# A change to a kernel

A Trainium2 kernel in Tile for eight cores. Each change is traced through the code before it is run; then its result is given, and at the end why.

## The inputs

From the reference program:

~~~python
kernel_name = 'mk_adaln_d1_jaxref_r8_604416'
~~~

The reference program's inputs, by name, type and shape, before any split over the cores:

~~~text
L0_attn_x: bfloat16 [32, 256, 128]
L0_attn_w_qkv: bfloat16 [384, 128]
L0_attn_b_qkv: bfloat16 [384]
L0_attn_w1_write: bfloat16 [64, 128]
L0_attn_w2_write: bfloat16 [64, 128]
L0_attn_w1_read: bfloat16 [64, 128]
L0_attn_w2_read: bfloat16 [64, 128]
L0_attn_w_out: bfloat16 [128, 128]
L0_attn_b_out: bfloat16 [128]
L0_attn_decay_logits: bfloat16 [16]
L0_attn_bias_scale: bfloat16 [16]
L0_ffn_Wg: bfloat16 [128, 8]
L0_ffn_W1: bfloat16 [8, 128, 256]
L0_ffn_W2: bfloat16 [8, 128, 256]
L0_ffn_W3: bfloat16 [8, 256, 128]
L0_c: bfloat16 [32, 128]
L0_wmod: bfloat16 [128, 768]
~~~

## The kernel

This version passes the check below.

~~~python
from concourse import mybir
import concourse.bass as bass
A = mybir.AluOpType
AF = mybir.ActivationFunctionType
AX = mybir.AxisListType
F = mybir.dt.float32
BF = mybir.dt.bfloat16
HF = mybir.dt.float16
SH = ("core_a", "core_b", "hbm")
def input_shard_spec():
    return {"L0_attn_x": (SH, None, None), "L0_c": (SH, None)}
def bcast(ap, axis, n):
    ap = ap.unsqueeze(axis)
    shape = list(ap.shape)
    shape[axis] = n
    return ap.to_broadcast(shape)
def kernel(tc, ins, outs):
    nc = tc.nc
    V, S, G, T = nc.vector, nc.scalar, nc.gpsimd, nc.tensor
    NB = 4
    x_d = ins["L0_attn_x"]
    out_v = outs[0].rearrange("(r b) (p n) d -> b p r (n d)", r=8, n=2)
    from contextlib import ExitStack
    with ExitStack() as es:
        cp = es.enter_context(tc.sbuf_pool(name="const", bufs=1))
        wk = es.enter_context(tc.sbuf_pool(name="work", bufs=2))
        big = es.enter_context(tc.sbuf_pool(name="big", bufs=3))
        dr = es.enter_context(tc.tile_pool(name="dram", bufs=1, space=bass.MemoryType.DRAM))
        x = cp.tile([128, NB, 2, 128], BF, name="x")
        def load_x(eng, b0, b1):
            eng.dma_start(out=x[:, b0:b1].rearrange("p b n d -> p b (n d)"), in_=x_d[b0:b1].rearrange("b (p n) d -> p b (n d)", n=2))
        c_sb = cp.tile([4, 128], BF, name="c_sb")
        wmod = cp.tile([128, 768], BF, name="wmod")
        wraw = cp.tile([128, 5, 128], BF, name="wraw")
        load_x(nc.sync, 0, 1)
        S.dma_start(out=c_sb[:], in_=ins["L0_c"][:, :])
        S.dma_start(out=wmod[:], in_=ins["L0_wmod"][:, :])
        S.preload_act_table_set("natural_log_exp_and_others")
        G.dma_start(out=wraw[:, 0:3, :], in_=ins["L0_attn_w_qkv"].rearrange("(s p) d -> p s d", p=128))
        for i, nm in enumerate(["w1_read", "w2_read", "w1_write", "w2_write"]):
            nc.sync.dma_start(out=wraw[64 * (i % 2):64 * (i % 2) + 64, 3 + i // 2, :], in_=ins["L0_attn_" + nm][:, :])
        bq = cp.tile([128, 384], BF, name="bq")
        V.memset(bq[:], 0.0)
        nc.sync.dma_start(out=bq[0:1, :], in_=ins["L0_attn_b_qkv"][:].unsqueeze(0))
        dl = cp.tile([128, 2, 16], BF, name="dl")
        nc.sync.dma_start(out=dl[:, 0, :], in_=ins["L0_attn_decay_logits"][:].partition_broadcast(128))
        nc.sync.dma_start(out=dl[:, 1, :], in_=ins["L0_attn_bias_scale"][:].partition_broadcast(128))
        load_x(nc.sync, 1, 4)
        ident = cp.tile([128, 128], BF, name="ident")
        G.memset(ident[:].bitcast(F), 0.0)
        G.affine_select(ident[:], ident[:], pattern=[[1, 128]], compare_op=A.not_equal, fill=1.0, base=0, channel_multiplier=-1)
        epst = cp.tile([128, 1], F, name="epst")
        V.memset(epst[:], 1e-5)
        row0 = cp.tile([128, 128], HF, name="row0")
        V.memset(row0[:], 0.0)
        V.memset(row0[0:1, :], 1.0)
        hT = [cp.tile([128, 257], HF, name=f"hT{b}") for b in range(NB)]
        for b in range(NB):
            V.memset(hT[b][:, 0:1], 0.0)
        identh = cp.tile([128, 128], HF, name="identh")
        x1 = [cp.tile([128, 2, 128], F, name=f"x1_{b}") for b in range(NB)]
        h2T = [cp.tile([128, 256], HF, name=f"h2T{b}") for b in range(NB)]
        hw = [cp.tile([128, 8, 256], BF, name=f"hw{b}") for b in range(NB)]
        ys = [cp.tile([128, 256], BF, name=f"ys{b}") for b in range(NB)]
        ev = [cp.tile([128, 8, 256], BF, name=f"ev{b}") for b in range(NB)]
        gab = cp.tile([128, NB, 2, 128], F, name="gab")
        wo = cp.tile([128, NB, 128], HF, name="wo")
        woT = cp.tile([128, 128], BF, name="woT")
        mod = cp.tile([128, 6, 4], F, name="mod")
        wqkvT = cp.tile([128, 384], BF, name="wqkvT")
        wl = cp.tile([128, 2, 2, 6, 16], BF, name="wl")
        fac = cp.tile([128, 2, 2, 16], F, name="fac")
        wmf = cp.tile([128, 2, 128], F, name="wmf")
        scT = cp.tile([128, 4], F, name="scT")
        scb = cp.tile([128, 4], BF, name="scb")
        with tc.psum_pool(name="psA", bufs=1) as ps:
            def mt(shape, dt, name, tag="p"):
                return ps.tile(shape, dt, name=name, tag=tag, bufs={"p": 2, "z": 1}[tag])
            def stats(src, mv, n):
                st = wk.tile([128, n, 6], F, name="st", bufs=3)
                for i in range(n):
                    V.bn_stats(st[:, i, :], src[:, i, :])
                for i in range(n):
                    V.bn_aggr(mv[:, i, :], st[:, i, :])
            xn = [cp.tile([128, 2, 128], HF, name=f"xn{b}") for b in range(NB)]
            mv1 = cp.tile([128, NB, 2, 2], F, name="mv1")
            rs1 = cp.tile([128, NB, 2], F, name="rs1")
            nm1 = cp.tile([128, NB, 2], F, name="nm1")
            def norm1(b0, b1, E):
                for b in range(b0, b1):
                    stats(x[:, b], mv1[:, b], 2)
                rs, nm = rs1[:, b0:b1].rearrange("p b n -> p (b n)"), nm1[:, b0:b1].rearrange("p b n -> p (b n)")
                mv = mv1[:, b0:b1].rearrange("p b n s -> p (b n) s")
                S.activation(rs, mv[:, :, 1], AF.Ln, bias=epst[:])
                S.activation(rs, rs, AF.Exp, scale=-0.5)
                yield
                V.scalar_tensor_tensor(nm, mv[:, :, 0], -1.0, rs, op0=A.mult, op1=A.mult)
                for b in range(b0, b1):
                    for n in range(2):
                        E.tensor_scalar(xn[b][:, n, :], x[:, b, n, :], rs1[:, b, n:n + 1], nm1[:, b, n:n + 1], op0=A.mult, op1=A.add)
                yield
            ctp = mt([128, 4], BF, "ctp")
            T.transpose(ctp[:], c_sb[:], ident[0:4, 0:4])
            ce = cp.tile([128, 4], F, name="ce")
            S.activation(ce[:], ctp[:], AF.Exp, scale=-1.0)
            n0 = norm1(0, 1, V)
            next(n0)
            V.tensor_scalar_add(ce[:], ce[:], 1.0)
            V.reciprocal(ce[:], ce[:])
            V.tensor_tensor(scb[:], ctp[:], ce[:], op=A.mult)
            next(n0)
            mp = mt([128, 6, 4], F, "mp", "z")
            for j in (0, 1, 3, 4):
                T.matmul(mp[:, j, :], lhsT=wmod[:, j * 128:(j + 1) * 128], rhs=scb[:], start=True, stop=True)
            tl = mt([128, 2, 128], BF, "tl")
            for i in range(2):
                T.transpose(tl[:, i, :], wraw[:, 3 + i, :], ident[:])
            mpv = mp[:].rearrange("p (a j) b -> p a j b", a=2)
            mov = mod[:].rearrange("p (a j) b -> p a j b", a=2)
            V.tensor_copy(mov[:, :, 0, :], mpv[:, :, 0, :])
            V.tensor_scalar_add(mov[:, :, 1, :], mpv[:, :, 1, :], 1.0)
            for rw in range(2):
                src = tl[:, rw, :].rearrange("p (w h c) -> p w c h", w=2, c=4)
                for w in range(2):
                    (S.copy if rw else V.tensor_copy)(wl[:, rw, w, 0:4, :], src[:, w])
                    (S.copy if rw else V.tensor_copy)(wl[:, rw, w, 4:6, :], src[:, w, 1:3, :])
            V.tensor_tensor(scT[:], ctp[:], ce[:], op=A.mult)
            def w_qkv():
                tp = mt([128, 3, 128], BF, "tp", "z")
                for i in range(3):
                    T.transpose(tp[:, i, :], wraw[:, i, :], ident[:])
                S.mul(wqkvT[:, 0:128], tp[:, 0, :], 8 ** -0.5)
                S.copy(wqkvT[:, 128:384], tp[:, 1:3, :].rearrange("p a b -> p (a b)"))
            qtok = [cp.tile([128, 2, 2112], BF, name=f"qtok{i}") for i in range(2)]
            ktok = [cp.tile([128, 2, 8, 128], BF, name=f"ktok{i}") for i in range(2)]
            K2 = [cp.tile([128, 8, 128], BF, name=f"K2_{i}") for i in range(2)]
            vtok = [cp.tile([128, 2, 16, 9], HF, name=f"vtok{b}") for b in range(NB)]
            msk = cp.tile([128, 2, 64], BF, name="msk")
            pos = cp.tile([128, 2], F, name="pos")
            G.iota(pos[:], pattern=[[128, 2]], base=-128, channel_multiplier=1, allow_small_or_imprecise_dtypes=True)
            def zero_tok(i):
                for kb in range(2):
                    G.memset(qtok[i][:, kb, 0:2048].rearrange("p (h x) -> p h x", x=128)[:, :, 0:64].bitcast(F), 0.0)
                    G.memset(ktok[i][:, kb, :, 0:64].bitcast(F), 0.0)
            def mask_tok(i):
                for kb in range(2):
                    V.tensor_copy(qtok[i][:, kb, 0:2048].rearrange("p (h x) -> p h x", x=128)[:, :, 64:128], bcast(msk[:, 0], 1, 16))
                    V.tensor_copy(ktok[i][:, kb, :, 64:128], bcast(msk[:, 1], 1, 8))
            zero_tok(0)
            G.memset(msk[:], 0.0)
            G.memset(msk[:, 1, 0:31], 1.0)
            G.affine_select(msk[:, 0, 0:31], msk[:, 0, 0:31], pattern=[[-4, 31]], compare_op=A.is_ge, fill=-1e36, base=-4, channel_multiplier=1)
            G.affine_select(msk[:, 1, 0:31], msk[:, 1, 0:31], pattern=[[-4, 31]], compare_op=A.is_ge, fill=0.0, base=-4, channel_multiplier=1)
            for j in range(4):
                G.affine_select(msk[:, 0, 31:63], msk[:, 0, 31:63], pattern=[[-4, 32]], compare_op=A.not_equal, fill=2.0 ** (-34 * (j - 2)), base=-j, channel_multiplier=1)
                G.affine_select(msk[:, 1, 31:63], msk[:, 1, 31:63], pattern=[[-4, 32]], compare_op=A.not_equal, fill=-2.0 ** (17 + 34 * (j - 2)), base=-j, channel_multiplier=1)
            for b in range(NB):
                G.memset(vtok[b][:, :, :, 8:9], 1.0)
            bout = cp.tile([1, 128], BF, name="bout")
            wg = cp.tile([128, 8], BF, name="wg")
            w1 = cp.tile([128, 8, 256], BF, name="w1")
            w2 = cp.tile([128, 8, 256], BF, name="w2")
            w3 = cp.tile([128, 8, 2, 128], BF, name="w3")
            gbo = cp.tile([128, NB, 128], HF, name="gbo")
            tieb = cp.tile([128, 8], F, name="tieb")
            mhalf = cp.tile([128, 2], F, name="mhalf")
            euler = cp.tile([128, 2], F, name="euler")
            lnd = cp.tile([128, 16], F, name="lnd")
            arg = cp.tile([128, 2, 2, 16], F, name="arg")
            def decay():
                S.activation(lnd[:], dl[:, 0, :], AF.Exp, scale=-1.0)
                S.activation(lnd[:], lnd[:], AF.Ln, bias=1.0)
                yield
                for kb in range(2):
                    V.tensor_scalar(arg[:, kb, 0, :], lnd[:], pos[:, kb:kb + 1], -1.0, op0=A.mult, op1=A.mult)
                    V.tensor_scalar(arg[:, kb, 1, :], lnd[:], pos[:, kb:kb + 1], None, op0=A.mult)
                S.activation(fac[:], arg[:], AF.Exp)
                yield
                V.tensor_tensor(fac[:, :, 0, :], fac[:, :, 0, :], bcast(dl[:, 1, :], 1, 2), op=A.mult)
                yield
            def late_setup():
                nc.sync.dma_start_transpose(woT[:].unsqueeze(1), ins["L0_attn_w_out"][:, :])
                nc.sync.dma_start(out=bout[:], in_=ins["L0_attn_b_out"][:].unsqueeze(0))
                nc.sync.dma_start(out=wg[:], in_=ins["L0_ffn_Wg"][:, :])
                for i in range(2):
                    G.memset(K2[i][64:128].rearrange("p i x -> p (i x)").bitcast(F), 0.0)
                V.tensor_copy(identh[:], ident[:])
                G.memset(mhalf[:], -0.5)
                G.memset(euler[:], 2.718281828459045)
                G.iota(tieb[:], pattern=[[1, 8]], base=0, channel_multiplier=0, allow_small_or_imprecise_dtypes=True)
                G.tensor_scalar(tieb[:], tieb[:], -1e-6, 0.0, op0=A.mult, op1=A.add)
                G.memset(gbo[:].bitcast(F), 0.0)
                S.copy(wmf[:], wmod[:].rearrange("p (a j d) -> p a j d", a=2, j=3)[:, :, 2])
                yield
                gp = mt([4, 2, 128], F, "gp", "z")
                for i in range(2):
                    T.matmul(gp[:, i, :], lhsT=scT[:], rhs=wmf[:, i], start=True, stop=True)
                yield
                gm = cp.tile([4, 2, 128], F, name="gm")
                gs = cp.tile([4, 2, 128], F, name="gs")
                gv = cp.tile([4, 2, 128], F, name="gv")
                V.tensor_scalar(gs[:], gp[:], 0.0, 2.0, op0=A.is_ge, op1=A.mult)
                V.tensor_copy(gv[:], gp[:])
                V.scalar_tensor_tensor(gm[:], gv[:], -1.0, gv[:], op0=A.mult, op1=A.max)
                V.tensor_scalar_max(gm[:], gm[:], 0.25)
                V.scalar_tensor_tensor(gm[:], gs[:], -1.0, gm[:], op0=A.add, op1=A.mult)
                gd = dr.tile([4, 256], F, name="gd")
                nc.sync.dma_start(out=gd[:], in_=gm[:].rearrange("b a d -> b (a d)"))
                nc.sync.dma_start(out=gab[:].rearrange("p b a d -> p (b a d)"), in_=gd[:].rearrange("b x -> (b x)").partition_broadcast(128))
                yield
                yield
                yield
                G.tensor_tensor(gbo[0:1], gab[0:1, :, 0, :], bcast(bout[:], 1, NB), op=A.mult)
                G.tensor_tensor(wo[:], gab[:, :, 0, :], bcast(woT[:], 1, NB), op=A.mult)
                nc.sync.dma_start(out=w1[:], in_=ins["L0_ffn_W1"].rearrange("e d h -> d e h"))
                nc.sync.dma_start(out=w2[:], in_=ins["L0_ffn_W2"].rearrange("e d h -> d e h"))
                nc.sync.dma_start(out=w3[:].rearrange("p e k d -> p (e k) d"), in_=ins["L0_ffn_W3"].rearrange("e (k p) d -> p (e k) d", p=128))
                yield
            res = {}
            def q_(v, o):
                return v[..., o:o + 8]
            def phase_p(b):
                E = V if b == 0 else G
                xp = mt([128, 256], F, "xp")
                xpv = xp[:].rearrange("p (q n) -> p n q", n=2)
                for n in range(2):
                    T.matmul(xpv[:, n, :], lhsT=xn[b][:, n, :], rhs=ident[:], start=True, stop=True)
                if b == 0:
                    w_qkv()
                yield
                V.tensor_scalar(hT[b][:, 1:257], xp[:], mod[:, 1, b:b + 1], mod[:, 0, b:b + 1], op0=A.mult, op1=A.add)
                if b == 0:
                    V.tensor_scalar_mul(bq[0:1, 0:128], bq[0:1, 0:128], 8 ** -0.5)
                yield
                q, k, v = qtok[b % 2], ktok[b % 2], vtok[b]
                P = wk.tile([128, 2, 6, 2, 2, 16], BF, name="P")
                qkv = wk.tile([128, 2, 384], F, name="qkv")
                qv = q[:].rearrange("p k (w y) -> p k w y", w=2)[:, :, :, 0:1024].rearrange("p k w (i x) -> p k w i x", x=128)
                kv = k[:, :, :, 0:64].rearrange("p k i (w x) -> p k w i x", w=2)
                q5 = qkv[:, :, 0:128].rearrange("p k (w i e) -> p k w i e", w=2, e=8)
                k5 = qkv[:, :, 128:256].rearrange("p k (w i e) -> p k w i e", w=2, e=8)
                def split(kb):
                    for r in range(2):
                        G.tensor_copy(q_(qv[:, kb], 8 * r), q5[:, kb])
                        G.tensor_copy(q_(kv[:, kb], 16 * r), k5[:, kb])
                    G.tensor_tensor(q_(qv[:, kb], 16), q5[:, kb], q_(qv[:, kb], 0), op=A.subtract)
                    G.tensor_tensor(q_(kv[:, kb], 8), k5[:, kb], q_(kv[:, kb], 0), op=A.subtract)
                for kb in range(2):
                    cur = hT[b][:, 1 + 128 * kb:129 + 128 * kb]
                    prv = hT[b][:, 128 * kb:128 + 128 * kb]
                    pb = mt([128, 2, 6, 2, 16], F, "pb")
                    pbv = pb[:].rearrange("p w c r h -> p (w c) r h")
                    T.matmul(pbv[:, :, 0, :], lhsT=cur, rhs=wl[:, 0].rearrange("p w c h -> p (w c h)"), start=True, stop=True)
                    T.matmul(pbv[:, 6:12, 1, :], lhsT=cur, rhs=wl[:, 1, 1].rearrange("p c h -> p (c h)"), start=True, stop=True)
                    T.matmul(pbv[:, 0:6, 1, :], lhsT=prv, rhs=wl[:, 1, 0].rearrange("p c h -> p (c h)"), start=True, stop=True)
                    S.copy(P[:].rearrange("p w c k r h -> p (w c) k (r h)")[:, :, kb, :], pbv.rearrange("p w r h -> p w (r h)"))
                    pa = mt([128, 384], F, "pa")
                    T.matmul(pa[:], lhsT=cur, rhs=wqkvT[:], start=True, stop=False)
                    T.matmul(pa[:], lhsT=row0[:], rhs=bq[:], start=False, stop=True)
                    if kb == 0:
                        V.tensor_copy(qkv[:, kb, :], pa[:])
                    else:
                        S.copy(qkv[:, kb, :], pa[:])
                    yield
                    if kb == 0 and b > 0:
                        split(0)
                p1 = P[:, 0].rearrange("p c k r h -> p c (k r h)")
                p2 = P[:, 1].rearrange("p c k r h -> p c (k r h)")
                L = wk.tile([128, 6, 64], BF, name="L")
                Y = wk.tile([128, 6, 64], BF, name="Y")
                G.tensor_tensor(Y[:, 0:3], p1[:, 1:4], bcast(p2[:, 0], 1, 3), op=A.mult)
                E.tensor_tensor(Y[:, 3:6], p1[:, 3:6], p2[:, 2:5], op=A.mult)
                V.tensor_tensor(L[:, 0:3], bcast(p1[:, 0], 1, 3), p2[:, 1:4], op=A.mult)
                V.tensor_tensor(L[:, 3:6], p1[:, 2:5], p2[:, 3:6], op=A.mult)
                if b > 0:
                    V.tensor_copy(v[:, :, :, 0:8], qkv[:, :, 256:384].rearrange("p k (h e) -> p k h e", e=8))
                    yield
                V.tensor_tensor(L[:], L[:], Y[:], op=A.subtract)
                E.tensor_tensor(Y[:], L[:], L[:], op=A.mult)
                if b == 0:
                    split(0)
                split(1)
                qk = wk.tile([128, 2, 16, 8], F, name="qk")
                qf = qkv[:, :, 0:128].rearrange("p k (h e) -> p k h e", e=8)
                kf = qkv[:, :, 128:256].rearrange("p k (h e) -> p k h e", e=8)
                if b > 0:
                    V.tensor_tensor(qk[:], qf, kf, op=A.mult)
                    yield
                ss = wk.tile([128, 64], F, name="ss")
                V.tensor_reduce(ss[:], Y[:].rearrange("p c m -> p m c"), axis=AX.X, op=A.add)
                V.tensor_scalar_max(ss[:], ss[:], 1e-24)
                S.activation(ss[:], ss[:], AF.Ln)
                S.activation(ss[:], ss[:], AF.Exp, scale=-0.5)
                if b == 0:
                    V.tensor_tensor(qk[:], qf, kf, op=A.mult)
                pd = wk.tile([128, 32], F, name="pd")
                V.tensor_reduce(pd[:], qk[:].rearrange("p k h e -> p (k h) e"), axis=AX.X, op=A.add)
                S.activation(pd[:], pd[:], AF.Exp)
                yield
                g = wk.tile([128, 2, 2, 16], F, name="g")
                V.tensor_tensor(g[:].rearrange("p k r h -> p (k r h)"), ss[:], fac[:].rearrange("p k r h -> p (k r h)"), op=A.mult)
                Lv = L[:].rearrange("p c (k r w i) -> p k r w i c", k=2, r=2, w=2)
                gv_ = g[:].rearrange("p k r (w i) -> p k r w i", w=2)
                Q = wk.tile([128, 2, 16, 128], BF, name="Q")
                K = wk.tile([128, 2, 8, 128], BF, name="K")
                for kb in range(2):
                    V.tensor_tensor(kv[:, kb, :, :, 24:27], Lv[:, kb, 1, :, :, 3:6], bcast(gv_[:, kb, 1], 3, 3), op=A.mult)
                    V.tensor_tensor(kv[:, kb, :, :, 27:30], Lv[:, kb, 1, :, :, 0:3], bcast(gv_[:, kb, 1], 3, 3), op=A.mult)
                    V.tensor_tensor(qv[:, kb, :, :, 24:30], Lv[:, kb, 0], bcast(gv_[:, kb, 0], 3, 6), op=A.mult)
                    nc.sync.dma_start_transpose(K[:, kb], k[:, kb].rearrange("p i x -> p (i x)"))
                    if kb == 0:
                        nc.sync.dma_start_transpose(Q[:, 0, 0:8], q[:, 0, 0:1024])
                        nc.sync.dma_start_transpose(Q[:, 0, 8:16], q[:, 0, 1024:2048])
                        nc.sync.dma_start(out=K2[b % 2][0:64], in_=K[0:64, 0])
                    else:
                        nc.sync.dma_start_transpose(Q[:, 1], q[:, 1, 0:2048])
                if b == 0:
                    V.tensor_copy(v[:, :, :, 0:8], qkv[:, :, 256:384].rearrange("p k (h e) -> p k h e", e=8))
                vd = wk.tile([128, 32, 9], BF, name="vd")
                G.tensor_tensor(vd[:], v[:].rearrange("p k h e -> p (k h) e"), bcast(pd[:], 2, 9), op=A.mult)
                res[b] = (Q, K, vd)
                yield
            TY = ((0, 0), (0, 1), (1, 1))
            su, pt = {}, {}
            def a_su(s):
                b, ty, h0 = s // 6, s % 6 // 2, 8 * (s % 2)
                Q, K, vd = res[b]
                kb, qb = TY[ty]
                ks = K2[b % 2] if ty == 1 else K[:, kb]
                u = su[s] = ps.tile([128, 8, 128], F, name="su", tag="su", bufs=2)
                for m in range(8):
                    T.matmul(u[:, m, :], lhsT=ks[:, m, :], rhs=Q[:, qb, h0 + m, :], start=m % 4 == 0, stop=m % 4 == 3, skip_group_check=True)
            def a_exp(s):
                p = pt[s] = big.tile([128, 8, 128], BF, name="pt", bufs=4)
                S.activation(p[:].rearrange("p m q -> p (m q)"), su.pop(s)[:].rearrange("p m q -> p (m q)"), AF.Exp)
            def a_pv(s):
                b, ty, h0 = s // 6, s % 6 // 2, 8 * (s % 2)
                kb, qb = TY[ty]
                if s % 6 == 0:
                    vd = res[b][2]
                    op = res[b, "op"] = ps.tile([128, 2, 16, 9], F, name="op", tag="op", bufs=1)
                    T.matmul(op[:].rearrange("p k h e -> p (k h e)"), lhsT=ident[:], rhs=vd[:].rearrange("p m e -> p (m e)"), start=True, stop=False, skip_group_check=True)
                op, p = res[b, "op"], pt.pop(s)
                for m in range(8):
                    T.matmul(op[:, qb, h0 + m, :], lhsT=p[:, m, :], rhs=vtok[b][:, kb, h0 + m, :], start=False, stop=s % 6 == 5 and m == 7, skip_group_check=True)
            def phase_z(b):
                op = res[b, "op"]
                om = op[:].rearrange("p k h e -> p (k h) e")
                rc = wk.tile([128, 32], F, name="rc")
                V.reciprocal(rc[:], om[:, :, 8])
                o = wk.tile([128, 2, 128], HF, name="o")
                V.tensor_tensor(o[:].rearrange("p k (h e) -> p (k h) e", e=8), om[:, :, 0:8], bcast(rc[:], 2, 8), op=A.mult)
                yield
                to = mt([128, 2, 128], HF, "to", "z")
                for kb in range(2):
                    T.transpose(to[:, kb, :], o[:, kb, :], identh[:])
                oT = wk.tile([128, 256], HF, name="oT")
                V.tensor_copy(oT[:], to[:].rearrange("p k t -> p (k t)"))
                yield
                wp = mt([128, 2, 128], F, "wp", "z")
                for n in range(2):
                    T.matmul(wp[:, n, :], lhsT=row0[:], rhs=gbo[:, b, :], start=True, stop=False)
                    T.matmul(wp[:, n, :], lhsT=oT[:].rearrange("p (q n) -> p n q", n=2)[:, n, :], rhs=wo[:, b, :], start=False, stop=True)
                V.tensor_tensor(x1[b][:], wp[:], x[:, b], op=A.add)
                yield
                mv = wk.tile([128, 2, 2], F, name="mv")
                rs = wk.tile([128, 2], F, name="rs")
                nm = wk.tile([128, 2], F, name="nm")
                stats(x1[b], mv, 2)
                G.tensor_scalar(rs[:], mv[:, :, 1], 1.0, 1e-5, op0=A.mult, op1=A.add)
                G.tensor_tensor(rs[:], rs[:], mhalf[:], op=A.pow)
                yield
                V.scalar_tensor_tensor(nm[:], mv[:, :, 0], -1.0, rs[:], op0=A.mult, op1=A.mult)
                xn2 = wk.tile([128, 2, 128], HF, name="xn2")
                for n in range(2):
                    V.tensor_scalar(xn2[:, n, :], x1[b][:, n, :], rs[:, n:n + 1], nm[:, n:n + 1], op0=A.mult, op1=A.add)
                yield
                th = mt([128, 2, 128], HF, "th", "z")
                for n in range(2):
                    T.transpose(th[:, n, :], xn2[:, n, :], identh[:])
                V.tensor_scalar(h2T[b][:], th[:].rearrange("p n t -> p (n t)"), mod[:, 4, b:b + 1], mod[:, 3, b:b + 1], op0=A.mult, op1=A.add)
                yield
                lp = mt([128, 2, 8], F, "lp", "z")
                for n in range(2):
                    T.matmul(lp[:, n, :], lhsT=h2T[b][:, 128 * n:128 * n + 128], rhs=wg[:], start=True, stop=True)
                lg = wk.tile([128, 2, 8], F, name="lg")
                V.tensor_tensor(lg[:], lp[:], bcast(tieb[:], 1, 2), op=A.add)
                mx = wk.tile([128, 2, 8], F, name="mx")
                for n in range(2):
                    V.max(mx[:, n, :], lg[:, n, :])
                ed = wk.tile([128, 2], F, name="ed")
                V.tensor_tensor(ed[:], mx[:, :, 1], mx[:, :, 0], op=A.subtract)
                G.tensor_tensor(ed[:], euler[:], ed[:], op=A.pow)
                yield
                k1 = wk.tile([128, 2, 8], F, name="k1")
                k2 = wk.tile([128, 2, 8], F, name="k2")
                V.tensor_tensor(k2[:], lg[:], mx[:, :, 1:2].to_broadcast([128, 2, 8]), op=A.is_ge)
                V.tensor_tensor(k1[:], lg[:], mx[:, :, 0:1].to_broadcast([128, 2, 8]), op=A.is_ge)
                wt = wk.tile([128, 3, 2], F, name="wt")
                V.tensor_scalar_add(wt[:, 0], ed[:], 1.0)
                V.reciprocal(wt[:, 0], wt[:, 0])
                V.tensor_tensor(wt[:, 1], ed[:], wt[:, 0], op=A.mult)
                V.tensor_tensor(wt[:, 2], wt[:, 0], wt[:, 1], op=A.subtract)
                cw = wk.tile([128, 2, 8], BF, name="cw")
                V.tensor_tensor(k2[:], k2[:], bcast(wt[:, 1], 2, 8), op=A.mult)
                V.tensor_tensor(k1[:], k1[:], bcast(wt[:, 2], 2, 8), op=A.mult)
                V.tensor_tensor(cw[:], k1[:], k2[:], op=A.add)
                yield
                tcw = mt([8, 2, 128], BF, "tcw", "z")
                for n in range(2):
                    T.transpose(tcw[:, n, :], cw[:, n, :], ident[:])
                cwT = wk.tile([8, 256], BF, name="cwT")
                V.tensor_copy(cwT[:], tcw[:].rearrange("p n t -> p (n t)"))
                cd = dr.tile([8, 256], BF, name=f"cd{b}")
                nc.sync.dma_start(out=cd[:], in_=cwT[:])
                wb = big.tile([128, 8, 256], BF, name="wb", bufs=2)
                nc.sync.dma_start(out=wb[:].rearrange("p e t -> p (e t)"), in_=cd[:].rearrange("e t -> (e t)").partition_broadcast(128))
                for _ in range(3):
                    yield
                E = G if b < NB - 1 else V
                E.tensor_tensor(hw[b][:, 0:4], wb[:, 0:4], bcast(h2T[b][:], 1, 4), op=A.mult)
                V.tensor_tensor(hw[b][:, 4:8], wb[:, 4:8], bcast(h2T[b][:], 1, 4), op=A.mult)
                yield
            M = {}
            def m_uv(j):
                b, e = j // 8, j % 8
                u = M[j] = ps.tile([128, 2, 2, 256], F, name="uv", tag="su", bufs=2)
                for m in range(2):
                    T.matmul(u[:, m, 0, :], lhsT=w1[:, e, 128 * m:128 * m + 128], rhs=h2T[b][:], start=True, stop=True)
                    T.matmul(u[:, m, 1, :], lhsT=w2[:, e, 128 * m:128 * m + 128], rhs=hw[b][:, e, :], start=True, stop=True)
            def m_act(j):
                u = M.pop(j)
                sl = wk.tile([128, 2, 256], BF, name="silu", bufs=3)
                hh = wk.tile([128, 2, 256], BF, name="hh", bufs=3)
                for m in range(2):
                    S.activation(sl[:, m], u[:, m, 0, :], AF.Silu)
                    V.tensor_tensor(hh[:, m], sl[:, m], u[:, m, 1, :], op=A.mult)
                M[j] = hh
            def m_y(j):
                b, e = j // 8, j % 8
                if e == 0:
                    M["y"] = mt([128, 2, 128], F, "yp")
                yp, hh = M["y"], M.pop(j)
                for m in range(2):
                    for n in range(2):
                        T.matmul(yp[:, n, :], lhsT=hh[:, m, 128 * n:128 * n + 128], rhs=w3[:, e, m, :], start=(e == 0 and n == 0 and m == 0), stop=(e == 7 and m == 1), skip_group_check=True)
                if e == 7:
                    yt = wk.tile([128, 2, 128], F, name="yt")
                    V.tensor_tensor(yt[:], yp[:], bcast(gab[:, b, 1, :], 1, 2), op=A.mult)
                    V.tensor_tensor(ys[b][:].rearrange("p (n d) -> p n d", n=2), yt[:], x1[b][:], op=A.add)
            def m_slot(j, last):
                if j + 1 <= last:
                    m_uv(j + 1)
                if j >= 1 and j - 1 in M:
                    m_y(j - 1)
                if j <= last:
                    m_act(j)
            bg = []
            def step():
                for g_ in list(bg):
                    if next(g_, 0) == 0:
                        bg.remove(g_)
            ET = mybir.EngineType
            start = {0: [phase_p(2)], 6: [phase_p(3)], 7: [phase_z(0)], 13: [phase_z(1)], 19: [phase_z(2)]}
            bg.append(phase_p(0))
            bg.append(decay())
            step()
            nr = norm1(1, 4, G)
            next(nr)
            step()
            step()
            next(nr)
            mask_tok(0)
            zero_tok(1)
            step()
            bg.append(phase_p(1))
            mask_tok(1)
            for i in range(3):
                step()
            bg.append(late_setup())
            while any(g_.gi_code.co_name == "phase_p" for g_ in bg):
                step()
            a_su(0)
            for t in range(25):
                if t < 23:
                    a_su(t + 1)
                if t >= 1:
                    a_pv(t - 1)
                if t < 24:
                    a_exp(t)
                bg += start.get(t, [])
                step()
            bg.append(phase_z(3))
            m_uv(0)
            for j in range(8):
                m_slot(j, 7)
                step()
            m_slot(8, 7)
            while bg:
                step()
            with tc.collective(replica_groups=[list(range(8))], shared_outs=[e[:] for e in ev], sems=NB) as cc:
                def send(b):
                    cc.remote_dma_broadcast_einops(ev[b][:], ys[b][:], remote_sem=cc.sems[b], repeat="R p f -> S p R f")
                send(0)
                m_uv(8)
                for j in range(8, 33):
                    m_slot(j, 31)
                    if j % 8 == 0 and j > 8:
                        send(j // 8 - 1)
                for b in range(NB):
                    cc.wait_inc(cc.sems[b], 16, acquire=[ev[b][:]])
                    nc.sync.dma_start(out=out_v[b], in_=ev[b][:])
~~~

## The check

Each version is built for the chip and then run in the instruction-level simulator with its race detector on. The run must end, and the outputs must be finite and agree with the reference within bounds. A version can fail by a data race, a semaphore race, a deadlock, NaN or inf, wrong values, a read of memory that it has not written, or a refusal by the build. The simulator fills memory that was never written with NaN and refuses most reads of bytes that still belong to an earlier tile. Tile gives a tile its slot at its first write; tiles of one tag take their slots in the order in which the code first writes them, while other ready work may be reordered; a deadlock over slots is found when the kernel is built. The race detector takes semaphore waits and drains, with what follows from them, as order. Queue order serves between TensorE's matmuls and transposes, except in the row-tile case below; on another engine it does not order a compute instruction's write after an earlier compute instruction's read, whatever the distance. It also counts as data races, when nothing orders them, two engines on one PSUM bank and 32-partition quadrant, reads included; two matmuls from different row tiles of one tiling mode into one bank and quadrant; and two Pool instructions in which different Q7 cores both read or both write the same 16 partitions, the cores being counted from each operand's start partition. A wait on an engine's compute instruction covers its earlier compute instructions. Most reads of SBUF or PSUM bytes last written under another tensor's name are refused, padding included.

## Change 1, to the kernel above

~~~diff
--- before.py
+++ after.py
@@ -26,6 +26,9 @@
         wk = es.enter_context(tc.sbuf_pool(name="work", bufs=2))
         big = es.enter_context(tc.sbuf_pool(name="big", bufs=3))
         dr = es.enter_context(tc.tile_pool(name="dram", bufs=1, space=bass.MemoryType.DRAM))
+        ET = mybir.EngineType
+        ms = es.enter_context(ExitStack())
+        ms.enter_context(tc.manual_schedule(engines={ET.PE, ET.Activation, ET.DVE, ET.Pool, ET.SP}))
         x = cp.tile([128, NB, 2, 128], BF, name="x")
         def load_x(eng, b0, b1):
             eng.dma_start(out=x[:, b0:b1].rearrange("p b n d -> p b (n d)"), in_=x_d[b0:b1].rearrange("b (p n) d -> p b (n d)", n=2))
@@ -498,15 +501,17 @@
             m_slot(8, 7)
             while bg:
                 step()
+            ms.close()
             with tc.collective(replica_groups=[list(range(8))], shared_outs=[e[:] for e in ev], sems=NB) as cc:
                 def send(b):
                     cc.remote_dma_broadcast_einops(ev[b][:], ys[b][:], remote_sem=cc.sems[b], repeat="R p f -> S p R f")
                 send(0)
-                m_uv(8)
-                for j in range(8, 33):
-                    m_slot(j, 31)
-                    if j % 8 == 0 and j > 8:
-                        send(j // 8 - 1)
+                with tc.manual_schedule(engines={ET.PE, ET.Activation, ET.DVE}):
+                    m_uv(8)
+                    for j in range(8, 33):
+                        m_slot(j, 31)
+                        if j % 8 == 0 and j > 8:
+                            send(j // 8 - 1)
                 for b in range(NB):
                     cc.wait_inc(cc.sems[b], 16, acquire=[ev[b][:]])
                     nc.sync.dma_start(out=out_v[b], in_=ev[b][:])
~~~

### Trace

1. The diff, hunk by hunk.
   - Hunk 1 defines `ET`, enters an ExitStack `ms` into `es`, and opens `tc.manual_schedule(engines={ET.PE, ET.Activation, ET.DVE, ET.Pool, ET.SP})` before the first tile. It touches no buffer or index. It governs the order of every later instruction on those five engines.
   - Hunk 2 closes `ms` after the `while bg` drain. It then wraps `m_uv(8)`, the `m_slot` loop and the sends in a second block over PE, Activation and DVE. Tags reached there are "su", "p", "silu", "hh" and "yt".

2. What the order means. As named, a manual schedule keeps each listed engine in the order of the code. The body of `manual_schedule` is not printed, so this is the reading used. Data dependencies always point from earlier code to later code, so they cannot form a cycle with code order. Slot waits can: a tile's first write waits for all accesses of the slot's earlier tile, and some of those may stand later in the code. Each tag therefore needs the question: is a slot's new tile written before the old tile's last access?

3. Tag "p", two slots, in setup. The order is `ctp`, `tl`, then `xp` of phase_p(0). `ctp` is last read by `V.tensor_tensor(scT[:], ctp[:], ce[:], op=A.mult)`, before `xp`. phase_p(0) evacuates its last `pa` in its segment 4, and phase_p(1) writes its `xp` one step later. No slot is requested early here.

4. Tag "z", one slot. `mp` is read into `mov` before `tp` of `w_qkv`. `gp` is the only z tile read one segment after its write. It is written in late_setup's second segment and read in the third, with phase_p(1) running in between, and that uses no z tile. `to`, `wp`, `th`, `lp` and `tcw` are each written and evacuated inside one segment. In code order the tag is clean.

5. Tag "su", two slots. At trip t, `a_su(t + 1)` takes the slot of su(t-1), whose `a_exp` stood at trip t-1. At t=0, su(1) takes the free slot; at t=12, su(13) follows exp(11); at t=22, su(23) follows exp(21). `m_uv(j+1)` before `m_act(j)` has the same shape. `pt` has four slots with a lifetime of one trip. Closed by the placing of `a_exp(t)` in every trip.

6. The work tags of phase_p. phase_p(2) starts at t=0 and reaches its eighth segment, with Q, K and vd, at t=7. Q(0) is last read by `a_su(5)`, issued at t=4. phase_p(3) starts at t=6 and writes Q(3) at t=13; Q(1) is last read by `a_su(11)` at t=10. No old tile is still to be read.

7. Tag "op", with `bufs=1`. op(1) is first written by the `lhsT=ident[:]` matmul in `a_pv(6)`, at t=7. op(0) is last read by `V.reciprocal(rc[:], om[:, :, 8])` and the following `V.tensor_tensor(o[:]...)`, in phase_z(0)'s first segment. That generator is added by `bg += start.get(t, [])` at t=7, after `a_pv(6)`. So here a new tile does precede the old one's last reads in the code. Does PE then wait on something that waits on PE?

8. t=7 by hand. PE holds `a_su(8)`, then the op(1) matmul, which waits for DVE. The step order is phase_p(2) segment 8, phase_p(3) segment 2, phase_z(0) segment 1. DVE's work before the reciprocal is phase_p(2)'s products from `ss`, `fac` and `L`, and phase_p(3)'s `hT[3]` from `xp`. That `xp` was written by PE at t=6, ahead of the blocked matmul. DVE reaches the reciprocal, op(0) is released, and PE goes on. This trip survives.

9. t=13 by hand. PE issues `a_su(14)`, then `a_pv(12)`. Since 12 % 6 == 0, it first writes op(2), which waits for op(1)'s readers in phase_z(1)'s first segment. `bg` now holds phase_p(3), phase_z(0), and the newly appended phase_z(1). phase_z(0) ran segment 1 at t=7, `oT` at 8, `x1` at 9, the stats at 10, `xn2` at 11 and `h2T` at 12. At t=13 it runs segment 7:
   - PE: `T.matmul(lp[:, n, :], lhsT=h2T[b][...], rhs=wg[:], ...)`, behind the op(2) matmul in PE's order.
   - DVE: `V.tensor_tensor(lg[:], lp[:], bcast(tieb[:], 1, 2), op=A.add)`, which needs that `lp`.
   
   Only afterwards does phase_z(1) put its reciprocal and its `o` product on DVE.

10. Can the ring open? The op(2) matmul waits for DVE's reads of op(1). Those stand behind `lg` in DVE's order. `lg` waits for the `lp` matmuls, which stand behind the op(2) matmul on PE. The Trainium skill gives PE an early pull only for LDWEIGHTS, with MATMULs in program order. A second op slot would break the ring, but the line says `bufs=1`. In the version before the change, DVE's ready reciprocal could be scheduled ahead of `lg`. Fixing both PE and DVE removes that freedom, so the wait is circular for every timing.

11. t=19 has the same shape: op(3) waits for phase_z(2)'s reads. phase_z(1), appended earlier, is then at its seventh segment with `lp` and `lg`. It is a second ring, met later.

12. The remaining places. In the second block m_uv, m_act and m_y keep code order, and "yp" has two p slots with its reads at e == 7. `ys[b]` is written by DVE before `send(b)` in the code. `ms.close()` follows the drain of `bg`. Nothing there comes earlier than t=13.

13. Weighing. No operand, shape or buffer changes, so a refusal over one of these, NaN and wrong values have no source of their own. The slot ring at t=13 is certain under code order on PE and DVE, and slot deadlocks are found while the kernel is built. The doubt left is the unseen meaning of `manual_schedule`. The forecast is a deadlock over the single "op" slot.

Verdict before the run: it deadlocks (chance of passing: 5 in 100).

### Result

The version deadlocked.

~~~text
concourse.bass_interp.DeadlockException: Deadlock detected!
Tile op_934 (needed by I-935, InstMatmult from kernel.py::345) is waiting for a slot of tag 'op' (without tag= or offset=, a tile's tag is its name) of pool 'psA' (bufs=1); all of that tag's slots are held by op_715.
If the tiles on a line above must be live at the same time, raise bufs= for their tag or give some of them another tag.
Core 0, ins I-936, InstMatmult from kernel.py::348 deadlocked waiting for instruction I-935, InstMatmult from kernel.py::345 to start in instruction I-936
Core 0, ins I-937, InstMatmult from kernel.py::348 deadlocked waiting for instruction I-936, InstMatmult from kernel.py::348 to start in instruction I-937
Core 0, ins I-937, InstMatmult from kernel.py::348 deadlocked waiting for instruction I-935, InstMatmult from kernel.py::345 to start in instruction I-937
Core 0, ins I-938, InstMatmult from kernel.py::348 deadlocked waiting for instruction I-936, InstMatmult from kernel.py::348 to start in instruction I-938
Core 0, ins I-939, InstMatmult from kernel.py::348 deadlocked waiting for instruction I-937, InstMatmult from kernels/tile_own_a
~~~

## Trying a fix

Steps 9 and 10 found this ring: op_934 is op(2), needed by I-935 (line 345), and op_715 is op(1). PSUM has no bank for a second slot, so each `phase_z` must start one trip earlier, placing its op reads before the next op write at all three handovers.

~~~diff
--- before.py
+++ after.py
@@ -465,5 +465,5 @@
                         bg.remove(g_)
             ET = mybir.EngineType
-            start = {0: [phase_p(2)], 6: [phase_p(3)], 7: [phase_z(0)], 13: [phase_z(1)], 19: [phase_z(2)]}
+            start = {0: [phase_p(2)], 6: [phase_p(3), phase_z(0)], 12: [phase_z(1)], 18: [phase_z(2)]}
             bg.append(phase_p(0))
             bg.append(decay())
~~~

At t=6, 12 and 18 the last `a_pv` of a batch precedes the step, so the reciprocal and the `o` product follow complete sums and precede the next op write. The z tiles are still evacuated within their segments, six trips apart, and no memory is added. The risk left is a fault hidden by this one, such as an ordering around the collective or a race under the fixed order; it weighs less than the closed ring. Chance of passing: 77 in 100.

The patched version passed the check.

The run confirms that the circular wait is gone, though each new op tile still waits for the one slot, and that nothing behind it fails the check; the patched version was not run on a chip. The cause's "each `phase_z` must start one trip earlier" is too strong: `phase_z(3)` keeps its place, and stepping `phase_z(1)` first at t=13 would also break that ring. By step 8 the handover at t=7 was no ring, so moving `phase_z(0)` was not needed for it. The try's "six trips apart" holds for the three moved starts of `phase_z`, not for the z tiles: at t=14 `phase_z(0)` writes `tcw` and `phase_z(1)` writes `wp`, one after the other. The patch cures the fault and keeps the change, but DVE's code order now puts those reads a trip earlier; no run tested the three moved starts separately.

## Why change 1 failed

The rule comes from the message and the check's text: a new tile waits until its tag's slot is released. Under a fixed code order on two engines, that release must not depend on work queued behind the new tile's first write. The kernel before change 1, which passed, has the same `start` and the same single slot; there the scheduler was free to put the ready reciprocal ahead of `lg`.

On a chip. The build stops while the instructions are being ordered, so no program exists and nothing reaches a chip.

The trace in hindsight. The forecast was right. Steps 9 and 10 decided it.

Step 1 is wrong in wrapping "the sends": `send(0)` stands before the second block, and only the three loop sends are inside. It is also too wide in "every later instruction on those five engines": `ms.close()` ends that block before the collective. Step 5 is wrong in "`a_exp(t)` in every trip": `if t < 24` leaves out the last of 25 trips, harmlessly, since no later su slot is taken there.

Steps 2 and 13 rested on the unprinted `manual_schedule`; the deadlock bears out the code-order reading. The pair of tiles in the message agrees with step 8's finding that t=7 survives. Step 11's second ring at t=19 was not reached by a run; in the patched version `18: [phase_z(2)]` removes it.

To carry over. When a change fixes several engines in code order, check for each tag, with its number of slots, whether the code writes a new tile before the last accesses of the tile whose slot it takes, and whether those accesses, or work ahead of them on their engine, need an instruction queued behind that write, directly or through other engines.
